# A change to a kernel

A Trainium2 kernel in Tile for eight cores. Each change is traced through the code before it is run; then its result is given, and at the end why.

## The inputs

From the reference program:

~~~python
kernel_name = 'mk_adaln_ffn_d1_seqx_r8_1d7a0b'
~~~

The reference program's inputs, by name, type and shape, before any split over the cores:

~~~text
x: bfloat16 [8, 128, 256]
cond_2048: bfloat16 [8, 256]
L0_cond_Wq: bfloat16 [128, 128]
L0_cond_Wo: bfloat16 [128, 128]
L0_ffn_gate_w: bfloat16 [32, 256]
L0_ffn_w1: bfloat16 [32, 256, 176]
L0_ffn_w2: bfloat16 [32, 176, 256]
L0_ffn_w3: bfloat16 [32, 256, 176]
L0_ffn_sw1: bfloat16 [256, 352]
L0_ffn_sw2: bfloat16 [352, 256]
L0_ffn_sw3: bfloat16 [256, 352]
~~~

## The kernel

This version passes the check below.

~~~python
from contextlib import ExitStack
import ml_dtypes
import numpy as np
from concourse import bass, mybir
from concourse.libnrt import (
    PhysicalAddress,
    get_dma_mask_from_physical,
    logical_to_physical_core_id,
)
BF = mybir.dt.bfloat16
F32 = mybir.dt.float32
ACT = mybir.ActivationFunctionType
ALU = mybir.AluOpType
AX = mybir.AxisListType
POOL = mybir.EngineType.Pool
NEG = -1e30
SAFE = 240.0
def input_shard_spec():
    m = ("core_a", "core_b", "hbm")
    return {
        "x": (m, None, None),
        "cond_2048": (m, None),
        "L0_ffn_w1": ("hbm", None, None),
        "L0_ffn_w3": ("hbm", None, None),
        "L0_ffn_w2": (("core_b", "hbm"), None, None),
    }
def _phys(lg, node):
    return logical_to_physical_core_id(lg, node & 1, trn_type="TRN2")
def _sync(tc, a, b):
    tc.add_manual_dep(
        a.ins,
        b.ins.name,
        mybir.DependencyInfo(mybir.DependencyClass.Sync, mybir.DependencyReason.DATA),
        reason="order of loads",
    )
def kernel(tc, ins, outs):
    nc = tc.nc
    out = outs[0]
    x, cond = ins["x"], ins["cond_2048"]
    Wq, Wo = ins["L0_cond_Wq"], ins["L0_cond_Wo"]
    gw = ins["L0_ffn_gate_w"]
    w1, w2, w3 = ins["L0_ffn_w1"], ins["L0_ffn_w2"], ins["L0_ffn_w3"]
    sw1, sw2, sw3 = ins["L0_ffn_sw1"], ins["L0_ffn_sw2"], ins["L0_ffn_sw3"]
    lt = np.repeat(np.tril(np.ones((8, 8)), -1), 128, axis=1).astype(ml_dtypes.bfloat16)
    lt_d = nc.inline_tensor(lt, name="lt_d")
    with ExitStack() as st:
        cp = st.enter_context(tc.sbuf_pool(name="cp", bufs=1))
        wp = st.enter_context(tc.sbuf_pool(name="wp", bufs=1))
        wk = st.enter_context(tc.sbuf_pool(name="wk", bufs=3))
        pp = st.enter_context(tc.psum_pool(name="pp", bufs=1))
        def ring(shape, dt, name):
            return pp.tile(shape, dt, tag="r", name=name, bufs=6)
        x_sb = cp.tile([128, 256], BF, name="x_sb")
        wq_sb = cp.tile([128, 128], BF, name="wq_sb")
        wo_sb = cp.tile([128, 128], BF, name="wo_sb")
        mcol = cp.tile([128, 2], BF, name="mcol")
        mrow = cp.tile([1, 256], BF, name="mrow")
        gw_sb = cp.tile([32, 256], BF, name="gw_sb")
        lt_sb = cp.tile([1, 8, 128], BF, name="lt_sb")
        warm = cp.tile([1, 2], F32, name="warm")
        nc.sync.dma_start(out=wq_sb[:], in_=Wq[:, :])
        nc.sync.dma_start(out=x_sb[:], in_=x[0])
        nc.sync.dma_start(out=wo_sb[:], in_=Wo[:, :])
        ident = cp.tile([128, 128], BF, name="ident")
        tri = cp.tile([128, 128], BF, name="tri")
        ones = cp.tile([128, 128], BF, name="ones")
        wqT = cp.tile([128, 8, 32], BF, name="wqT")
        th = cp.tile([128, 32], F32, name="th")
        wqc = cp.tile([128, 128], BF, name="wqc")
        v_sb = cp.tile([128, 2, 8, 17], BF, name="v_sb")
        s1 = wp.tile([128, 2, 352], BF, name="s1")
        s3 = wp.tile([128, 2, 352], BF, name="s3")
        s2 = wp.tile([128, 3, 256], BF, name="s2")
        W1 = [wp.tile([128, 2, 8, 176], BF, name=f"w1_{b}") for b in range(4)]
        W3 = [wp.tile([128, 2, 8, 176], BF, name=f"w3_{b}") for b in range(4)]
        W2 = [wp.tile([128, 11, 256], BF, name=f"w2_{b}") for b in range(4)]
        S2 = wp.tile([128, 11, 256], BF, name="S2")
        ST = [wp.tile([128, 2, 2, 2, 2, 176], BF, name=f"st{b}") for b in range(4)]
        every = cp.tile([1, 8, 32], BF, name="every")
        yall = [cp.tile([128, 4, 256], BF, name=f"yall{g}") for g in range(2)]
        for g in range(2):
            nc.vector.memset(yall[g][:], 0.0)
        nc.gpsimd.memset(ones[:], 1.0)
        nc.gpsimd.dma_start(out=mcol[:], in_=cond[0].rearrange("(p j) -> p j", j=2))
        nc.gpsimd.affine_select(
            out=ident[:], in_=ones[:], pattern=[[-1, 128]], compare_op=ALU.is_equal,
            fill=0.0, base=0, channel_multiplier=1,
        )
        nc.gpsimd.dma_start(out=mrow[:], in_=cond[:, :])
        nc.gpsimd.dma_start(out=gw_sb[:], in_=gw[:, :])
        cc = st.enter_context(
            tc.collective(
                replica_groups=[list(range(8))],
                shared_outs=[every[:], yall[0][:], yall[1][:]] + [t[:] for t in W1 + W3 + W2],
                sems=16,
            )
        )
        landed = {}
        def load(key, out_, in_):
            d = nc.sync.dma_start(out=out_, in_=in_)
            done = list(landed.values())
            if len(done) >= 4:
                _sync(tc, d, done[-4])
            landed[key] = d
        def stage(b):
            for k, w in enumerate((w1, w3)):
                for q in range(2):
                    e0 = 8 * q + 2 * b
                    load(
                        (b, k, q),
                        ST[b][:, k, q],
                        w[e0 : e0 + 2].rearrange("e (p j) i -> p e (j i)", j=2),
                    )
        w2v = w2.rearrange("e i d -> (e i) d").rearrange("(p m) d -> p m d", m=11)
        stage(0)
        load("s1", s1[:], sw1[:, :].rearrange("(p j) i -> p j i", j=2))
        load("s3", s3[:], sw3[:, :].rearrange("(p j) i -> p j i", j=2))
        load("d0", S2[0:64], w2v[0:64])
        stage(1)
        stage(2)
        load("d1", S2[64:128], w2v[64:128])
        load("s2a", s2[:, 0:2], sw2[0:256].rearrange("(m p) d -> p m d", p=128))
        load("s2b", s2[0:96, 2], sw2[256:352])
        stage(3)
        cs, ls, ys = cc.sems[0], cc.sems[1], cc.sems[2:4]
        ws, vs = (cc.sems[4:8], cc.sems[8:12]), cc.sems[12:16]
        def to(arm, q):
            r = arm.logical % 8
            p = PhysicalAddress.from_phys(_phys(arm.logical - r + q, arm.node_id_4))
            return dict(rid=p.rid, pnc=p.pnc)
        def share(seq):
            for arm in tc.SwitchCoreId([POOL], n=256):
                r = arm.logical % 8
                z, q4 = r & 1, r & 3
                for kind, b in seq:
                    if kind == "d":
                        pieces = [
                            (
                                [bass.Src(S2[32 * b : 32 * b + 32])],
                                [
                                    bass.Dst(
                                        W2[b][32 * q4 : 32 * q4 + 32],
                                        write_sem=vs[b].sem,
                                        **to(arm, c),
                                    )
                                    for c in (r, r ^ 1, r ^ 2, r ^ 3)
                                ],
                            )
                        ]
                    else:
                        pieces = [
                            (
                                [bass.Src(ST[b][:, kind, q, e, j])],
                                [
                                    bass.Dst(
                                        (W1, W3)[kind][b][:, j, 4 * z + 2 * q + e],
                                        write_sem=ws[kind][b].sem,
                                        **to(arm, c),
                                    )
                                    for c in (r, r ^ 1)
                                ],
                            )
                            for q in range(2)
                            for e in range(2)
                            for j in range(2)
                        ]
                    cc.remote_dma_fused(
                        [bass.RemoteDMATransfer(pieces=pieces, dma_engine_mask=0xFFFF)],
                        local_sem=ls,
                    )
            for kind, b in seq:
                if kind == "d":
                    cc.wait_inc(vs[b], 64, acquire=[W2[b][:]])
                else:
                    cc.wait_inc(ws[kind][b], 32, acquire=[(W1, W3)[kind][b][:]])
        share([(0, 0)])
        share([(1, 0)])
        pid = nc.gpsimd.partition_id()
        nc.gpsimd.dma_start(
            out=lt_sb[:], in_=lt_d[bass.ds(pid, 1), :].rearrange("o (r p) -> o r p", p=128)
        )
        nc.gpsimd.affine_select(
            out=tri[:], in_=ones[:], pattern=[[1, 128]], compare_op=ALU.is_gt,
            fill=0.0, base=0, channel_multiplier=-1,
        )
        share([("d", 0), ("d", 1)])
        share([(0, 1)])
        share([(1, 1)])
        st.enter_context(
            tc.manual_schedule(
                engines={mybir.EngineType.PE, mybir.EngineType.Activation, mybir.EngineType.DVE}
            )
        )
        nc.vector.memset(warm[:], 0.0)
        nc.scalar.activation(warm[:], warm[:], ACT.Exp)
        nc.vector.memset(wqT[:], 0.0)
        def idle(n):
            for _ in range(n):
                nc.tensor.matmul(dm[:], lhsT=ident[:], rhs=ident[:], start=True, stop=True)
        qT = [cp.tile([128, 2, 128], BF, name=f"qT{u}") for u in range(2)]
        ctxT = cp.tile([128, 2, 128], BF, name="ctxT")
        cT = cp.tile([128, 2, 128], BF, name="cT")
        PA = cp.tile([128, 4, 2, 2, 128], BF, name="PA")
        PB = cp.tile([128, 4, 2, 128], BF, name="PB")
        PC = cp.tile([128, 4, 2, 128], BF, name="PC")
        woT = cp.tile([128, 128], BF, name="woT")
        gwT = cp.tile([128, 2, 32], BF, name="gwT")
        rec = cp.tile([128, 2, 8], F32, name="rec")
        ctxn = cp.tile([128, 2, 8, 16], BF, name="ctxn")
        nmrow = cp.tile([1, 256], BF, name="nmrow")
        xs = cp.tile([128, 1], F32, name="xs")
        xsb = cp.tile([128, 1], BF, name="xsb")
        sq = cp.tile([128, 16, 16], F32, name="sq")
        mb = cp.tile([128, 2, 128], F32, name="mb")
        sqh = cp.tile([128, 16], F32, name="sqh")
        sqm = cp.tile([128, 1], BF, name="sqm")
        big = cp.tile([1, 1], F32, name="big")
        flag = cp.tile([1, 1], mybir.dt.int32, name="flag")
        vmc = cp.tile([128, 1], BF, name="vmc")
        vw = cp.tile([1, 128], BF, name="vw")
        def small(shape, dt, name, tag="m"):
            return pp.tile(shape, dt, tag=tag, name=name)
        dm = small([128, 128], F32, "dm", "c")
        tp = ring([128, 128], BF, "tp")
        nc.tensor.transpose(tp[:], wq_sb[:], ident[:])
        nc.vector.tensor_copy(wqT[:, :, 0:16], tp[:].rearrange("p (h c) -> p h c", c=16))
        nc.scalar.copy(wqc[:], tp[:])
        for u in range(2):
            t = ring([128, 256], F32, "qp")
            nc.tensor.matmul(
                t[:],
                lhsT=wqT[:, 4 * u : 4 * u + 4, :].rearrange("p h c -> p (h c)"),
                rhs=x_sb[:].rearrange("d (p j) -> d j p", j=2),
                start=True,
                stop=True,
            )
            eng = nc.scalar.copy if u == 0 else nc.vector.tensor_copy
            eng(qT[u][:].rearrange("p j q -> p (j q)"), t[:])
        vp = ring([128, 2, 8, 16], F32, "vp")
        for t in range(2):
            nc.tensor.matmul(vp[:, t], lhsT=x_sb[:, t::2], rhs=wqc[:], start=True, stop=True)
        nc.scalar.activation(sq[:], vp[:].rearrange("p t h c -> p (t h) c"), ACT.Square)
        wop = small([128, 128], BF, "wop")
        nc.tensor.transpose(wop[:], wo_sb[:], ident[:])
        sA = [ring([128, 2, 256], F32, "sA") for _ in range(4)]
        for u in range(2):
            for i in range(4):
                nc.tensor.matmul(
                    sA[i][:, u],
                    lhsT=qT[u][32 * i : 32 * i + 32, 0],
                    rhs=qT[u][32 * i : 32 * i + 32].rearrange("p j q -> p (j q)"),
                    start=True,
                    stop=True,
                )
        for i in range(4):
            nc.scalar.activation(
                PA[:, i].rearrange("p u j q -> p u (j q)"), sA[i][:], ACT.Exp, scale=0.25
            )
        nc.vector.tensor_reduce(sqh[:], sq[:], AX.X, ALU.add)
        nc.vector.tensor_reduce(xs[:], x_sb[:], AX.X, ALU.add)
        nc.vector.tensor_reduce(sqm[:], sqh[:], AX.X, ALU.max)
        nc.vector.tensor_scalar_mul(xsb[:], xs[:], 1.0 / 256.0)
        sqp = ring([1, 128], F32, "sqp")
        nc.tensor.matmul(sqp[:], lhsT=sqm[:], rhs=ident[:], start=True, stop=True)
        vmp = ring([128, 1], F32, "vmp")
        nc.tensor.matmul(vmp[:], lhsT=wqc[:], rhs=xsb[:], start=True, stop=True)
        def values(t):
            nc.vector.tensor_scalar(
                v_sb[:, t, :, 0:16], vp[:, t], mcol[:, t : t + 1], None, ALU.mult
            )
            nc.vector.tensor_scalar(
                v_sb[:, t, :, 16:17],
                mcol[:, t : t + 1].unsqueeze(1).broadcast_to([128, 8, 1]),
                1e-30,
                None,
                ALU.max,
            )
        values(0)
        nc.vector.tensor_reduce(big[:], sqp[:], AX.X, ALU.max)
        values(1)
        nc.vector.tensor_scalar(flag[:], big[:], SAFE, None, ALU.is_gt)
        nc.vector.tensor_copy(woT[:], wop[:])
        nc.vector.tensor_copy(vmc[:], vmp[:])
        nc.vector.tensor_scalar(nmrow[:], mrow[:], -1.0, 1.0, ALU.mult, ALU.add)
        sB = [ring([128, 2, 128], F32, "sB") for _ in range(4)]
        def scores_b(ii):
            for u in range(2):
                for i in ii:
                    nc.tensor.matmul(
                        sB[i][:, u],
                        lhsT=qT[u][32 * i : 32 * i + 32, 1],
                        rhs=qT[u][32 * i : 32 * i + 32, 1],
                        start=True,
                        stop=True,
                    )
        def flip(pc, ii):
            for k, i in enumerate(ii):
                for u in range(2):
                    nc.tensor.transpose(pc[:, k, u], PA[:, i, u, 1], ident[:])
        def unload(pc, ii):
            n = len(ii)
            nc.vector.tensor_copy(PC[:, ii[0] : ii[0] + n], pc[:, 0:n])
        scores_b([0, 1])
        pc0 = small([128, 2, 2, 128], BF, "pc0")
        flip(pc0, [0, 1])
        unload(pc0, [0, 1])
        pc2 = ring([128, 1, 2, 128], BF, "pc2")
        flip(pc2, [2])
        scores_b([2, 3])
        for i in range(4):
            nc.scalar.activation(PB[:, i], sB[i][:], ACT.Exp, scale=0.25)
        pc3 = ring([128, 1, 2, 128], BF, "pc3")
        flip(pc3, [3])
        unsafe = nc.values_load(
            flag[:],
            engines=(
                mybir.EngineType.PE,
                mybir.EngineType.Activation,
                mybir.EngineType.DVE,
            ),
            skip_runtime_bounds_check_because="the flag is only compared with zero",
        )
        unload(pc2, [2])
        unload(pc3, [3])
        with tc.If(unsafe):
            negm = cp.tile([1, 2, 128], BF, name="negm")
            fm = cp.tile([128, 1], F32, name="fm")
            fp = cp.tile([128, 2, 128], BF, name="fp")
            nc.vector.tensor_scalar(
                negm[:], mrow[:].rearrange("o (p j) -> o j p", j=2), -4 * NEG, 4 * NEG,
                ALU.mult, ALU.add,
            )
            for j in range(2):
                for i in range(4):
                    for u in range(2):
                        fs = ring([128, 2, 128], F32, "fs")
                        nc.tensor.matmul(
                            fs[:],
                            lhsT=qT[u][32 * i : 32 * i + 32, j],
                            rhs=qT[u][32 * i : 32 * i + 32],
                            start=True,
                            stop=False,
                        )
                        nc.tensor.matmul(
                            fs[:], lhsT=ones[0:1, :], rhs=negm[:], start=False, stop=True
                        )
                        nc.vector.tensor_reduce(fm[:], fs[:], AX.XY, ALU.max)
                        nc.vector.tensor_scalar_mul(fm[:], fm[:], -0.25)
                        nc.scalar.activation(fp[:], fs[:], ACT.Exp, bias=fm[:], scale=0.25)
                        ft = ring([128, 2, 128], BF, "ft")
                        for kt in range(2):
                            nc.tensor.transpose(ft[:, kt], fp[:, kt], ident[:])
                        last = PC if j == 0 else PB
                        nc.vector.tensor_copy(PA[:, i, u, j], ft[:, 0])
                        nc.vector.tensor_copy(last[:, i, u], ft[:, 1])
        cps = [ring([128, 8, 32], F32, "cps0"), ring([128, 8, 32], F32, "cps1")]
        def context(j):
            for i in range(4):
                for u in range(2):
                    h = 4 * u + i
                    last = PC if j == 0 else PB
                    for kt, l in enumerate((PA[:, i, u, j], last[:, i, u])):
                        nc.tensor.matmul(
                            cps[j][:, h, 0:17],
                            lhsT=l,
                            rhs=v_sb[:, kt, h],
                            start=kt == 0,
                            stop=kt == 1,
                        )
        def normalize(j):
            nc.vector.reciprocal(rec[:, j], cps[j][:, :, 16])
            nc.vector.tensor_tensor(
                ctxn[:, j],
                cps[j][:, :, 0:16],
                rec[:, j].unsqueeze(2).broadcast_to([128, 8, 16]),
                ALU.mult,
            )
        def turn(j, copy):
            ctp = ring([128, 128], BF, "ctp")
            nc.tensor.transpose(ctp[:], ctxn[:, j].rearrange("p h c -> p (h c)"), ident[:])
            copy(ctxT[:, j], ctp[:])
        def project(j):
            cpj = ring([128, 128], F32, "cpj")
            nc.tensor.matmul(cpj[:], lhsT=ctxT[:, j], rhs=woT[:], start=True, stop=True)
            nc.vector.scalar_tensor_tensor(
                cT[:, j], cpj[:], mcol[:, j : j + 1], mb[:, j], ALU.mult, ALU.add
            )
        context(0)
        normalize(0)
        context(1)
        gwp = ring([128, 2, 32], BF, "gwp")
        for j in range(2):
            nc.tensor.transpose(gwp[:, j], gw_sb[:, j::2], ident[0:32, 0:32])
        vwp = ring([1, 128], F32, "vwp")
        nc.tensor.matmul(vwp[:], lhsT=vmc[:], rhs=woT[:], start=True, stop=True)
        turn(0, nc.scalar.copy)
        normalize(1)
        nc.vector.tensor_copy(vw[:], vwp[:])
        idle(3)
        turn(1, nc.scalar.copy)
        mbp = ring([128, 2, 128], F32, "mbp")
        for j in range(2):
            nc.tensor.matmul(mbp[:, j], lhsT=nmrow[:, j::2], rhs=vw[:], start=True, stop=True)
        nc.vector.tensor_copy(mb[:], mbp[:])
        project(0)
        nc.vector.tensor_copy(gwT[:], gwp[:])
        idle(4)
        nc.scalar.activation(warm[:], warm[:], ACT.Silu)
        project(1)
        groups = [(-1, [0, 1, 2])]
        for b in range(4):
            groups += [(b, [0, 1, 2, 3]), (b, [4, 5, 6, 7]), (b, [8, 9, 10])]
        H = {}
        def lhs_of(gi, w, m, j):
            b = groups[gi][0]
            if b < 0:
                nn = 96 if m == 2 else 128
                return (s1, s3)[w][:, j, 128 * m : 128 * m + nn], nn
            return (W1, W3)[w][b][:, j].rearrange("p e i -> p (e i)")[:, m::11], 128
        def up(gi, js, w):
            b, ms = groups[gi]
            if (gi, w) not in H:
                H[gi, w] = ring([128, 4, 128], F32, "hp")
            hp = H[gi, w]
            for j in js:
                for k, m in enumerate(ms):
                    lhs, nn = lhs_of(gi, w, m, j)
                    nc.tensor.matmul(
                        hp[0:nn, k],
                        lhsT=lhs,
                        rhs=cT[:, j],
                        start=j == 0 and k == 0,
                        stop=j == 1,
                        skip_group_check=True,
                    )
        HH = {}
        def act(gi):
            b, ms = groups[gi]
            n = len(ms)
            h1, h3 = H[gi, 0], H[gi, 1]
            sg = wk.tile([128, 4, 128], BF, tag="sg", name="sg")
            hh = wk.tile([128, 4, 128], BF, tag="hh", name="hh", bufs=13)
            cuts = [(slice(0, 128), slice(0, n))]
            if b < 0:
                cuts = [(slice(0, 128), slice(0, 2)), (slice(0, 96), slice(2, 3))]
            for sl, kk in cuts:
                nc.scalar.activation(sg[sl, kk], h1[sl, kk], ACT.Silu)
                nc.vector.tensor_mul(hh[sl, kk], sg[sl, kk], h3[sl, kk])
            HH[gi] = hh
        top = cp.tile([128, 8], F32, name="top")
        rep = cp.tile([128, 32], F32, name="rep")
        ex = cp.tile([128, 32], F32, name="ex")
        es_ = cp.tile([128, 1], F32, name="es_")
        mask = cp.tile([128, 32], BF, name="mask")
        cnt = cp.tile([1, 32], BF, name="cnt")
        gate = cp.tile([128, 32], BF, name="gate")
        keep = cp.tile([128, 32], F32, name="keep")
        G = cp.tile([128, 4, 128], BF, name="G")
        gexp = cp.tile([128, 4, 8, 16], BF, name="gexp")
        mine = cp.tile([128, 256], BF, name="mine")
        up(0, [0], 0)
        up(0, [0], 1)
        rl = small([128, 32], F32, "rl")
        for j in range(2):
            nc.tensor.matmul(rl[:], lhsT=cT[:, j], rhs=gwT[:, j], start=j == 0, stop=j == 1)
        up(0, [1], 0)
        up(0, [1], 1)
        up(1, [0], 0)
        nc.vector.max(out=top[:], in_=rl[:])
        nc.vector.tensor_scalar(th[:], rl[:], top[:, 0:1], 0.5, ALU.subtract, ALU.mult)
        nc.scalar.activation(th[:], th[:], ACT.Tanh)
        nc.vector.memset(top[:, 6:8], 3e38)
        nc.vector.match_replace(
            out=rep[:], in_to_replace=top[:], in_values=rl[:], imm_value=-3e38
        )
        nc.vector.tensor_tensor(mask[:], rep[:], rl[:], ALU.not_equal)
        ct_ps = small([1, 32], F32, "ct_ps")
        nc.tensor.matmul(ct_ps[:], lhsT=ones[:, 0:1], rhs=mask[:], start=True, stop=True)
        nc.vector.tensor_copy(cnt[:], ct_ps[:])
        up(1, [1], 0)
        up(1, [0, 1], 1)
        inc = cc.remote_dma_broadcast_einops(
            every[:], cnt[:], remote_sem=cs, repeat="R p f -> S p R f"
        )
        cc.wait_inc(cs, inc, acquire=[every[:]])
        share([(0, 2)])
        share([(1, 2)])
        share([("d", 2), ("d", 3)])
        share([(0, 3)])
        share([(1, 3)])
        for w in (0, 1):
            up(2, [0, 1], w)
        act(0)
        for w in (0, 1):
            up(3, [0, 1], w)
        act(1)
        nc.vector.tensor_scalar(rep[:], th[:], -1.0, 1.0, ALU.mult, ALU.add)
        nc.vector.reciprocal(rep[:], rep[:])
        nc.vector.scalar_tensor_tensor(ex[:], th[:], 1.0, rep[:], ALU.add, ALU.mult)
        nc.vector.tensor_reduce(es_[:], ex[:], AX.X, ALU.add)
        nc.vector.reciprocal(es_[:], es_[:])
        for w in (0, 1):
            up(4, [0, 1], w)
        act(2)
        yp = pp.tile([128, 256], F32, tag="c", name="yp")
        def weigh(gi):
            b, ms = groups[gi]
            n = len(ms)
            hh = HH[gi]
            if b >= 0:
                nc.vector.tensor_mul(
                    hh[:, :n], hh[:, :n], G[:, b].unsqueeze(1).broadcast_to([128, n, 128])
                )
        def down(gi):
            b, ms = groups[gi]
            hh, n = HH[gi], len(ms)
            for k, m in enumerate(ms):
                if b < 0:
                    nn = 96 if m == 2 else 128
                    l, r = hh[0:nn, k], s2[0:nn, m]
                else:
                    l, r = hh[:, k], W2[b][:, m]
                nc.tensor.matmul(
                    yp[:],
                    lhsT=l,
                    rhs=r,
                    start=False,
                    stop=gi == len(groups) - 1 and k == n - 1,
                )
        ps_ = small([128, 32], F32, "ps_")
        nc.tensor.matmul(ps_[:], lhsT=tri[:], rhs=mask[:], start=True, stop=False)
        act(3)
        for r in range(8):
            nc.tensor.matmul(
                ps_[:], lhsT=lt_sb[:, r], rhs=every[:, r], start=False, stop=r == 7
            )
        for w in (0, 1):
            up(5, [0, 1], w)
        nc.vector.scalar_tensor_tensor(keep[:], ps_[:], 256.0, mask[:], ALU.is_lt, ALU.mult)
        nc.vector.scalar_tensor_tensor(gate[:], ex[:], es_[:], keep[:], ALU.mult, ALU.mult)
        for e in range(2):
            nc.vector.tensor_copy(
                gexp[:, :, e::2],
                gate[:]
                .rearrange("p (q b e) -> p b q e", b=4, e=2)[:, :, :, e : e + 1]
                .broadcast_to([128, 4, 4, 16]),
            )
        act(4)
        gps = small([128, 4, 128], F32, "gps")
        for b in range(4):
            nc.tensor.matmul(
                gps[:, b],
                lhsT=gexp[:, b].rearrange("p e i -> p (e i)"),
                rhs=ident[:],
                start=True,
                stop=True,
            )
        nc.scalar.copy(G[:, 0:2], gps[:, 0:2])
        weigh(1)
        act(5)
        for w in (0, 1):
            up(6, [0, 1], w)
        nc.scalar.copy(G[:, 2:4], gps[:, 2:4])
        nc.tensor.matmul(yp[:], lhsT=ident[:], rhs=x_sb[:], start=True, stop=False)
        down(0)
        weigh(2)
        act(6)
        weigh(3)
        down(1)
        down(2)
        weigh(4)
        down(3)
        for gi in (7, 8, 9):
            for w in (0, 1):
                up(gi, [0, 1], w)
            if gi < 9:
                weigh(gi - 2)
            act(gi)
            down(gi - 3)
        for gi in (10, 11, 12):
            weigh(gi - 3)
            for w in (0, 1):
                up(gi, [0, 1], w)
            if gi == 12:
                weigh(10)
                weigh(11)
            act(gi)
            if gi == 10:
                down(7)
        weigh(12)
        for gi in (8, 9, 10, 11, 12):
            down(gi)
        nc.scalar.copy(mine[:], yp[:])
        for arm in tc.SwitchCoreId([POOL], n=256):
            r = arm.logical % 8
            dst = _phys(arm.logical - r, arm.node_id_4)
            p = PhysicalAddress.from_phys(dst)
            cc.remote_dma(
                yall[r // 4][:, r % 4],
                mine[:],
                remote_sem=ys[r // 4],
                pid=p.pnc,
                routing_id=p.rid,
                dma_engine_mask=get_dma_mask_from_physical(arm.pa.phys, dst),
            )
            if r == 0:
                for g in range(2):
                    tot = 0
                    for q in range(4 * g, 4 * g + 4):
                        ps = _phys(arm.logical + q, arm.node_id_4)
                        tot += bin(get_dma_mask_from_physical(ps, dst)).count("1")
                    cc.wait_inc(ys[g], tot, acquire=[yall[g][:]])
        ov = out.rearrange("r p f -> p r f")
        nc.sync.dma_start(out=ov[:, 0:4], in_=yall[0][:])
        nc.scalar.dma_start(out=ov[:, 4:8], in_=yall[1][:])
        cc.wait_inc(
            ls,
            192,
            acquire_for_writing=[S2[:]] + [t[:] for t in ST],
            block_collective=True,
        )
~~~

## The check

Each version is built for the chip and then run in the instruction-level simulator with its race detector on. The run must end, and the outputs must be finite and agree with the reference within bounds. A version can fail by a data race, a semaphore race, a deadlock, NaN or inf, wrong values, a read of memory that it has not written, or a refusal by the build. The simulator fills memory that was never written with NaN and refuses most reads of bytes that still belong to an earlier tile. Tile gives a tile its slot at its first write; tiles of one tag take their slots in the order in which the code first writes them, while other ready work may be reordered; a deadlock over slots is found when the kernel is built.

## Change 1, to the kernel above

~~~diff
--- before.py
+++ after.py
@@ -242,6 +242,7 @@
         nc.scalar.activation(sq[:], vp[:].rearrange("p t h c -> p (t h) c"), ACT.Square)
         wop = small([128, 128], BF, "wop")
         nc.tensor.transpose(wop[:], wo_sb[:], ident[:])
+        nc.scalar.copy(woT[:], wop[:])
         sA = [ring([128, 2, 256], F32, "sA") for _ in range(4)]
         for u in range(2):
             for i in range(4):
@@ -257,17 +258,15 @@
                 PA[:, i].rearrange("p u j q -> p u (j q)"), sA[i][:], ACT.Exp, scale=0.25
             )
         nc.vector.tensor_reduce(sqh[:], sq[:], AX.X, ALU.add)
-        nc.vector.tensor_reduce(xs[:], x_sb[:], AX.X, ALU.add)
         nc.vector.tensor_reduce(sqm[:], sqh[:], AX.X, ALU.max)
-        nc.vector.tensor_scalar_mul(xsb[:], xs[:], 1.0 / 256.0)
-        sqp = ring([1, 128], F32, "sqp")
+        sqp = small([1, 128], F32, "sqp")
         nc.tensor.matmul(sqp[:], lhsT=sqm[:], rhs=ident[:], start=True, stop=True)
-        vmp = ring([128, 1], F32, "vmp")
-        nc.tensor.matmul(vmp[:], lhsT=wqc[:], rhs=xsb[:], start=True, stop=True)
-        def values(t):
+        for t in range(2):
             nc.vector.tensor_scalar(
                 v_sb[:, t, :, 0:16], vp[:, t], mcol[:, t : t + 1], None, ALU.mult
             )
+        nc.vector.tensor_reduce(big[:], sqp[:], AX.X, ALU.max)
+        for t in range(2):
             nc.vector.tensor_scalar(
                 v_sb[:, t, :, 16:17],
                 mcol[:, t : t + 1].unsqueeze(1).broadcast_to([128, 8, 1]),
@@ -275,13 +274,10 @@
                 None,
                 ALU.max,
             )
-        values(0)
-        nc.vector.tensor_reduce(big[:], sqp[:], AX.X, ALU.max)
-        values(1)
         nc.vector.tensor_scalar(flag[:], big[:], SAFE, None, ALU.is_gt)
-        nc.vector.tensor_copy(woT[:], wop[:])
-        nc.vector.tensor_copy(vmc[:], vmp[:])
+        nc.vector.tensor_reduce(xs[:], x_sb[:], AX.X, ALU.add)
         nc.vector.tensor_scalar(nmrow[:], mrow[:], -1.0, 1.0, ALU.mult, ALU.add)
+        nc.vector.tensor_scalar_mul(xsb[:], xs[:], 1.0 / 256.0)
         sB = [ring([128, 2, 128], F32, "sB") for _ in range(4)]
         def scores_b(ii):
             for u in range(2):
@@ -304,13 +300,18 @@
         pc0 = small([128, 2, 2, 128], BF, "pc0")
         flip(pc0, [0, 1])
         unload(pc0, [0, 1])
+        vmp = ring([128, 1], F32, "vmp")
         pc2 = ring([128, 1, 2, 128], BF, "pc2")
         flip(pc2, [2])
+        nc.tensor.matmul(vmp[:], lhsT=wqc[:], rhs=xsb[:], start=True, stop=True)
+        nc.vector.tensor_copy(vmc[:], vmp[:])
         scores_b([2, 3])
         for i in range(4):
             nc.scalar.activation(PB[:, i], sB[i][:], ACT.Exp, scale=0.25)
         pc3 = ring([128, 1, 2, 128], BF, "pc3")
         flip(pc3, [3])
+        vwp = ring([1, 128], F32, "vwp")
+        nc.tensor.matmul(vwp[:], lhsT=vmc[:], rhs=woT[:], start=True, stop=True)
         unsafe = nc.values_load(
             flag[:],
             engines=(
@@ -333,7 +334,7 @@
             for j in range(2):
                 for i in range(4):
                     for u in range(2):
-                        fs = ring([128, 2, 128], F32, "fs")
+                        fs = small([128, 2, 128], F32, "fs")
                         nc.tensor.matmul(
                             fs[:],
                             lhsT=qT[u][32 * i : 32 * i + 32, j],
@@ -347,12 +348,13 @@
                         nc.vector.tensor_reduce(fm[:], fs[:], AX.XY, ALU.max)
                         nc.vector.tensor_scalar_mul(fm[:], fm[:], -0.25)
                         nc.scalar.activation(fp[:], fs[:], ACT.Exp, bias=fm[:], scale=0.25)
-                        ft = ring([128, 2, 128], BF, "ft")
+                        ft = small([128, 2, 128], BF, "ft")
                         for kt in range(2):
                             nc.tensor.transpose(ft[:, kt], fp[:, kt], ident[:])
                         last = PC if j == 0 else PB
                         nc.vector.tensor_copy(PA[:, i, u, j], ft[:, 0])
                         nc.vector.tensor_copy(last[:, i, u], ft[:, 1])
+        nc.vector.tensor_copy(vw[:], vwp[:])
         cps = [ring([128, 8, 32], F32, "cps0"), ring([128, 8, 32], F32, "cps1")]
         def context(j):
             for i in range(4):
@@ -391,17 +393,15 @@
         gwp = ring([128, 2, 32], BF, "gwp")
         for j in range(2):
             nc.tensor.transpose(gwp[:, j], gw_sb[:, j::2], ident[0:32, 0:32])
-        vwp = ring([1, 128], F32, "vwp")
-        nc.tensor.matmul(vwp[:], lhsT=vmc[:], rhs=woT[:], start=True, stop=True)
-        turn(0, nc.scalar.copy)
-        normalize(1)
-        nc.vector.tensor_copy(vw[:], vwp[:])
-        idle(3)
-        turn(1, nc.scalar.copy)
         mbp = ring([128, 2, 128], F32, "mbp")
         for j in range(2):
             nc.tensor.matmul(mbp[:, j], lhsT=nmrow[:, j::2], rhs=vw[:], start=True, stop=True)
+        turn(0, nc.scalar.copy)
+        normalize(1)
         nc.vector.tensor_copy(mb[:], mbp[:])
+        idle(3)
+        turn(1, nc.scalar.copy)
+        idle(2)
         project(0)
         nc.vector.tensor_copy(gwT[:], gwp[:])
         idle(4)
~~~

### Trace

1. The diff in order.
- Hunk 1: adds `nc.scalar.copy(woT[:], wop[:])` on ACT, reading the bank of tag "m".
- Hunk 2: moves the `xs`/`xsb` work later, moves `sqp` from ring "r" to tag "m", and removes `vmp` and its matmul from here. It unrolls `values` into two loops with the `big` reduction between.
- Hunk 3: drops the DVE copies into `woT` and `vmc`; `xs`, `nmrow`, `xsb` now follow `flag`.
- Hunk 4: `vmp` is written after `flip(pc2, [2])` with its copy to `vmc` next; `vwp` is written after `flip(pc3, [3])`.
- Hunks 5 and 6: `fs` and `ft` move to tag "m"; `vw` is copied after the If.
- Hunk 7: the `mbp` matmuls go before `turn(0)`, `mb` is copied after `normalize(1)`, and `idle(2)` is added.

2. PSUM space. Tag "r" has `bufs=6`; "m" and "c" take the pool's `bufs=1`. Each is padded to a bank: 6 + 1 + 1 = 8 banks, the chip's count. No tag is added. The largest moved tile, `fs`, is 2·128·4 = 1024 bytes, inside one 2 KiB bank. The total is unchanged.

3. Tag "m", one slot. First writes run `wop`, `sqp`, `pc0`, (`fs`, `ft`, ... in the If), `rl`. Can `sqp` get the bank? It needs `wop` released. The only reader of `wop` is now the ACT copy, which in ACT order follows Square and precedes the four `PA` exponentials. It needs only the transpose, issued on PE before the `sA` matmuls. No cycle arises there.

4. `pc0` needs `sqp` released, that is `tensor_reduce(big[:], sqp[:], ...)` on DVE. The DVE queue ahead of it holds `sqh`, `sqm` and the two `v_sb[..., 0:16]` products. These need `sq` (ACT), `vp` (PE) and `mcol` (DMA). `sqp`'s matmul precedes `flip(pc0, ...)` on PE and needs `sqm`. Nothing there waits on a PE instruction from `pc0` onward, so the chain ends.

5. Ring "r" by first write: 1 `tp`, 2–3 `qp`, 4 `vp`, 5–8 `sA0..3`, 9 `sB0`, 10 `sB1`, 11 `pc2`, 12 `vmp`, 13 `sB2`, 14 `sB3`, 15 `pc3`, 16 `vwp`, 17 `cps0`, 18 `cps1`, 19 `gwp`, 20 `mbp`, 21–22 `ctp`, 23–24 `cpj`, then `hp`. The `vmp` tile is created before `pc2` but written after it; the slot goes with the first write, so the order of the calls is harmless.

6. First trips of the ring. At `sA2`, slots are held by `tp`, `qp0`, `qp1`, `vp`, `sA0`, `sA1`: six. `tp` is read by the copies to `wqT` and `wqc`, and the two `qp` by the copies to `qT`, all placed before `sA`. Two of these slots serve `sA2` and `sA3`. At `sB0` the holders are `vp` and four `sA`, so it takes the sixth. `sB1` needs `vp` (DVE, step 4) or `sA0` (first Exp); neither depends on `sB1`.

7. Middle trip. At `sB3` the possible holders are `sB0`, `sB1`, `pc2`, `vmp`, `sB2`, `sB3`: exactly six, provided every `sA` is released. The four Exp precede the `PB` exponentials on ACT and need only the `sA` matmuls. Could `vmp` block? Its reader `nc.vector.tensor_copy(vmc[:], vmp[:])` follows `unload(pc0, [0, 1])` on DVE, which needs `flip(pc0)`, earlier on PE than the `vmp` matmul. It does not wait on `sB2`.

8. `pc3` then needs a slot from `vmp` or `sB0`; `sB0` is read by the first `PB` Exp, `vmp` by the copy just named. `vwp` takes another and needs `vmc` (DVE) and `woT` (ACT); both copies stand earlier on their queues than anything waiting on `vwp`. No waiting loop forms.

9. Does `vwp` held across the If starve anything? `unload(pc2, [2])` and `unload(pc3, [3])` come before the If on DVE, and the `PB` Exp before it on ACT, so at `cps0` the only ring holder that must last is `vwp`. `fs`/`ft` no longer draw on the ring. `nc.vector.tensor_copy(vw[:], vwp[:])` comes after the If unconditionally, so `vw` is written on both paths.

10. Inside the If with one slot. `fs` needs `pc0` released: its unload precedes the If on DVE. `ft`'s transposes read `fp`, made by the ACT Exp that reads `fs` after the DVE maximum, so all readers of `fs` precede `ft`. The next `fs` waits on two DVE copies of `ft`, which precede the next maximum. From trip 1 of 16 to the last, `ft` to `rl`, each hand-over points backwards.

11. After the If, PE runs `context(0)`, `context(1)`, `gwp`, `mbp`, `ctp`. `mbp` reads `nmrow` and `vw`; DVE copies `vw` before `normalize(0)`, so PE waits on nothing later. Holders at `mbp`: `cps0`, `cps1`, `gwp`, `mbp`; with both `ctp` six at most, and `cps0` is released by `normalize(0)`. `cpj0` finds `cps0`, `cps1` or `mbp` released by earlier DVE entries. `gwp` is held until `gwT`, after `project(0)`, and needs no more.

12. Is anything read before its write? `project(0)` reads `mb[:, 0]`; `tensor_copy(mb[:], mbp[:])` stands before it on DVE. `vmp` reads `xsb`, written from `xs` after `flag` and before `unload(pc0)`. `woT` is created before hunk 1, with `PA` and `ctxT`. `v_sb` columns 0:16 and 16:17 are both written for t = 0 and 1 before `context`. `dm` is assigned well before the new `idle(2)`, and `yp` takes tag "c" only later.

13. Are DVE same-engine chains unsafe, such as `xs` to `xsb` with one operation between? The Trainium skill warns that the pipeline flush does not make a same-engine read-after-write safe and that a semaphore does; these are tracked tile accesses, for which Tile emits the waits.

14. Bank conflicts. The Trainium skill's PSUM page says two engines on one bank and quadrant collide, reads included. `vp` is read by Square on ACT and by the products on DVE; the products follow `sqm`, which depends on Square's output. `fs` is read by DVE, then by ACT with `bias=fm[:]`, which depends on that reduction. `wop`, `vmp` and `vwp` each have a single reader.

15. Operands and values. ACT reads PSUM bf16 `wop` and writes SBUF, which is legal. `mbp[:, 0]` and `mbp[:, 1]` are single matmuls with `start=True`, so the second's clearing of bits destroys no sum. The mean path still computes x-mean times Wq transposed times `woT`; nothing numeric changes.

16. Weighing: no fault was found. The riskiest new access is `vwp`, held in the ring across the If; it is closed by `tensor_copy(vw[:], vwp[:])` directly after the block, with `unload(pc2)`/`unload(pc3)` freeing their own slots first. The one-slot `fs`/`ft` alternation closes through `fp`. The forecast is that the version passes.

Verdict before the run: it passes the check (chance of passing: 88 in 100).

### Result

The version passed the check.

## Why change 1 passed

A near version deadlocked:

~~~text
concourse.bass_interp.DeadlockException: Deadlock detected!
Tile fs_1849 (needed by I-1844, BassTileConditionalBlock from kernel.py::326) is waiting for a slot of tag 'r' of pool 'pp' (bufs=6); only 1 of that tag's slots is held (by vwp_1835), but this control-flow block can't start until as many are free as its body uses.
If the tiles on a line above must be live at the same time, raise bufs= for their tag or give some of them another tag.
Core 0, ins I-2025, InstTensorCopy from kernel.py::357 deadlocked waiting for instruction I-1844, BassTileConditionalBlock from kernel.py::326 to start in instruction I-2025
[cut]
~~~

From that version to this one:

~~~diff
--- before.py
+++ after.py
@@ -335,5 +335,5 @@
                 for i in range(4):
                     for u in range(2):
-                        fs = ring([128, 2, 128], F32, "fs")
+                        fs = small([128, 2, 128], F32, "fs")
                         nc.tensor.matmul(
                             fs[:],
@@ -349,5 +349,5 @@
                         nc.vector.tensor_scalar_mul(fm[:], fm[:], -0.25)
                         nc.scalar.activation(fp[:], fs[:], ACT.Exp, bias=fm[:], scale=0.25)
-                        ft = ring([128, 2, 128], BF, "ft")
+                        ft = small([128, 2, 128], BF, "ft")
                         for kt in range(2):
                             nc.tensor.transpose(ft[:, kt], fp[:, kt], ident[:])
~~~

The place where it could most easily have broken is `vwp`. Its matmul now stands before `with tc.If(unsafe)` and takes a slot of tag `r`, while its reader, `nc.vector.tensor_copy(vw[:], vwp[:])`, stands after the block. So one of the six ring slots is still held when the block wants to start.

The deciding rule comes from the message: a control-flow block "can't start until as many are free as its body uses". In the near version `fs` and `ft` were `ring` tiles, 16 of each over the loops, so the body could use all 6 slots and 5 were free. The block waited for `vwp`; the copy that releases `vwp` waited for the block to start. That copy is I-2025, an `InstTensorCopy` at line 357: counting on from the hunk headers, line 357 is `nc.vector.tensor_copy(vw[:], vwp[:])`. That is a closed cycle, although only one slot was held.

Here `fs = small(...)` and `ft = small(...)` put the body on tag `m`, which has one slot. Its previous tile, `pc0`, is read by `unload(pc0, [0, 1])` ahead of the block, so that slot can come free, and `vwp` no longer matters to the block. In the kernel before change 1, `fs` and `ft` were ring tiles too, but `vwp` was first written after the block.

Whether the run took the unsafe branch is not shown.

On a chip. No chip run of this version is shown, and a pass in the simulator leaves that open.

The trace in hindsight. Step 9 decided it: it asked whether `vwp`, held across the If, starves anything, and closed this with "`fs`/`ft` no longer draw on the ring" and the copy to `vw` after the block. The near run confirms that this was the danger. Step 10 supplied the other half, `pc0` unloaded before the block.

The trace checked slots trip by trip; it did not state the rule that the block needs its slots free before it starts, which the message gives.

Recounted: 6 + 1 + 1 banks, 16 trips, six possible holders at `sB3`, and six at most with both `ctp`. The pass settles the slot doubts of steps 3 to 11 for the build and the simulator.

To carry over. When a change moves a tile's first write ahead of a Tile `If` while its last reader stays behind it on an engine held to the written order, as DVE is here by `tc.manual_schedule`, count that tag's slots used in the body: with the held tile, they must fit within `bufs`, or the held tile must use another tag, or the body must use one whose slots are released before the block.
